# A change to a kernel

A Trainium2 kernel in raw Bass. Each change is traced through the code before it is run; then its result is given, and at the end why.

## The inputs

The reference program's inputs, by name, type and shape:

~~~text
x: float32 [16, 128, 128]
ctx_1024: float32 [16, 128, 128]
L0_attn_gamma1: float32 [128]
L0_attn_beta1: float32 [128]
L0_attn_wq: float32 [128, 16, 8]
L0_attn_wk: float32 [128, 16, 8]
L0_attn_wv: float32 [128, 16, 8]
L0_attn_wo: float32 [16, 8, 128]
L0_attn_w1: float32 [128, 512]
L0_attn_b1: float32 [512]
L0_attn_w2: float32 [512, 128]
L0_attn_b2: float32 [128]
L0_xattn_q_w: float32 [128, 128]
L0_xattn_q_b: float32 [128]
L0_xattn_kv_w: float32 [256, 128]
L0_xattn_kv_b: float32 [256]
L0_xattn_qn_w: float32 [8]
L0_xattn_qn_b: float32 [8]
L0_xattn_kn_w: float32 [8]
L0_xattn_kn_b: float32 [8]
L0_xattn_out_w: float32 [128, 128]
L0_xattn_out_b: float32 [128]
L0_ffn_W1: float32 [8, 128, 512]
L0_ffn_b1: float32 [8, 512]
L0_ffn_W2: float32 [8, 512, 128]
L0_ffn_b2: float32 [8, 128]
~~~

## The kernel

This version passes the check below. Parts that the changes do not touch are left out, as marked.

~~~python
from contextlib import ExitStack
import numpy as np
import concourse.bass as bass
from concourse import mybir
F32 = mybir.dt.float32
BF16 = mybir.dt.bfloat16
I32 = mybir.dt.int32
U32 = mybir.dt.uint32
ALU = mybir.AluOpType
ACT = mybir.ActivationFunctionType
AX = mybir.AxisListType
P = 128
B = 16
H = 16
HD = 8
GB = 4
G = B // GB
W = GB * P
NTOK = B * P
NF = 4
NE = 8
SLOTS = B + NE - 1
ROW = P + 4
STAB = 0.001
LN_EXP = "natural_log_exp_and_others"
NO_TOKEN = 65536.0
TERMS_K = (0, 0, 0, 1, 1, 2)
TERMS_Q = (0, 1, 2, 0, 1, 0)
KROWS = HD * len(TERMS_K)
AHEAD = 3
RING = 4
HALF = 64
CONSTS = ("ident", "center", "mean8", "same_head", "rotate", "cos", "sin", "lower", "ones", "row0")
def constants():
    i = np.arange(P)
    same = (i[:, None] // HD == i[None, :] // HD).astype(np.float32)
    d = i % 64 // 8
    feature = 16 * (i % 8) + 8 * (i // 64) + d
    permute = (i[:, None] == feature[None, :]).astype(np.float32)
    freq = 1.0 / 10000.0 ** (np.arange(0, HD, 2, dtype=np.float32) / HD)
    ang = np.arange(P, dtype=np.float32)[None, :] * freq[d // 2][:, None]
    scale = HD ** -0.5
    rot = np.zeros((P, P), np.float32)
    rot[i[1::2], i[0::2]] = -1.0
    rot[i[0::2], i[1::2]] = 1.0
    row0 = np.zeros((P, P), np.float32)
    row0[0] = 1.0
    mats = {
        "ident": np.eye(P), "center": (np.eye(P) - same / HD) @ permute,
        "mean8": permute.T @ (same / HD) @ permute, "same_head": same, "rotate": permute.T @ rot @ permute, "cos": np.cos(ang) * scale, "sin": np.sin(ang) * scale,
        "lower": (i[:, None] < i[None, :]), "ones": np.ones((P, P)), "row0": row0,
    }
    small = np.zeros((P, 64), np.float32)
    small[:, 0:H] = i[:, None] // HD == np.arange(H)[None, :]
    small[:, 16:16 + NE] = np.arange(NE)[None, :]
    small[:, 32:48] = i[:, None] + P * np.arange(B)[None, :]
    return np.ascontiguousarray(np.concatenate([mats[n].astype(np.float32) for n in CONSTS] + [small], 1))
def decoder_layer(nc, x, ctx_in, attn_w, w1, w2, col_params, row_params, xw, eW1, eb1, eW2, eb2, consts, ones_row,
                  out):
    packed_scr = [nc.dram_tensor(f"{n}_packed_scratch", (2, len(TERMS_K), P // 2, NTOK), BF16).ap() for n in "kq"]
    sorted_scr = nc.dram_tensor("sorted_scratch", (SLOTS * P, ROW), F32).ap()
    out_rows = out.rearrange("b s e -> (b s) e")
    with ExitStack() as ctx:
        def sb(name, shape, dt=F32):
            return ctx.enter_context(nc.sbuf_tensor(name, shape, dt))
        def sem(name):
            return ctx.enter_context(nc.semaphore(name))
        X = sb("X", [P, NTOK])
        N = sb("N", [P, NTOK])
        LNT = sb("LNT", [P, NTOK])
        QP = sb("QP", [P, NTOK])
        KP = sb("KP", [P, NTOK])
        V = sb("V", [P, NTOK])
        ADD = sb("ADD", [P, NTOK])
        CTX = sb("CTX", [P, NTOK])
        KVS = sb("KVS", [P, B, P + H + 4])
        PART = sb("PART", [P, 2, 3, W], BF16)
        QPK = sb("QPK", [P, H // 2, NTOK], BF16)
        KPK = sb("KPK", [P, H // 2, NTOK], BF16)
        EW1 = sb("EW1", [P, NE, NF * P])
        EW2 = sb("EW2", [P, NE, NF, P])
        VAUG = sb("VAUG", [P, B, H, HD + 1])
        EXPS = CTX[:, :].rearrange("p (r w) -> p r w", r=4)
        qpk_f = QPK[:, :, :].rearrange("p i t -> p (i t)").bitcast(F32)
        kpk_f = KPK[:, :, :].rearrange("p i t -> p (i t)").bitcast(F32)
        HT = qpk_f[:, 0:4096].rearrange("p (r c w) -> p r c w", r=2, c=NF)
        CTXT = qpk_f[:, 4096:6144]
        X2 = KVS[:, :, 0:ROW]
        XS = kpk_f[:, 0:SLOTS * ROW].rearrange("p (s r) -> p s r", s=SLOTS)
        XST = qpk_f[:, 0:SLOTS * P]
        HE = kpk_f[:, SLOTS * ROW:SLOTS * ROW + 2 * NF * P].rearrange("p (c t) -> p c t", c=2 * NF)
        C = sb("C", [P, len(CONSTS) * P + 64])
        K = {n: C[:, i * P:(i + 1) * P] for i, n in enumerate(CONSTS)}
        head_mask = C[:, len(CONSTS) * P:len(CONSTS) * P + H]
        expert_no = C[:, len(CONSTS) * P + 16:len(CONSTS) * P + 16 + NE]
        token_no = C[:, len(CONSTS) * P + 32:len(CONSTS) * P + 48]
        WA = sb("WA", [P, 4, P])
        WQ, WK, WV, WO = (WA[:, n, :] for n in range(4))
        W1 = sb("W1", [P, NF * P])
        W2 = sb("W2", [P, NF, P])
        XW = sb("XW", [P, 4, P])
        XWT = sb("XWT", [P, 4, P])
        cols = sb("cols", [P, 18])
        GAMMA, BETA, QB, KB, QNW, QNB, KNW, KNB = (cols[:, i:i + 1] for i in range(8))
        QBC, KBC = cols[:, 16:17], cols[:, 17:18]
# ... lines 106 to 111 left out
        mv = sb("mv", [P, 4, B, 2])
        lnv = sb("lnv", [P, 4, B])
        rstd = sb("rstd", [P, 4, B])
        RD = sb("RD", [P, B, H])
        M = sb("M", [P, RING, H])
        NEGM = sb("NEGM", [H, RING, P], BF16)
# ... lines 118 to 120 left out
        OH = V[:, 0:P].rearrange("p (b e) -> p b e", e=NE)
# ... lines 122 to 127 left out
        XBS = ADD[:, 0:P]
        RES = ADD[:, P:3 * P].rearrange("p (a e) -> p a e", a=2)
        OUTN = ADD[:, 3 * P:4 * P]
# ... lines 131 to 134 left out
        ps = ctx.enter_context(nc.psum_tensor("ps", [P, 8, W], F32))
        def cs(g):
            return slice(g * W, (g + 1) * W)
        def blk(t, b):
            return t[:, b * P:(b + 1) * P]
        def rows_of(t, g):
            return t[:, cs(g)].rearrange("p (b e) -> p b e", b=GB)
        def bank_rows(bank):
            return ps[:, bank, :].rearrange("p (b e) -> p b e", b=GB)
# ... lines 144 to 168 left out
        s_x1b = sem("s_x1b")
# ... lines 170 to 177 left out
        s_aff = [sem("s_aff_k"), sem("s_aff_q")]
        s_hi = [sem("s_hi_k"), sem("s_hi_q")]
        s_r1 = [sem("s_r1_k"), sem("s_r1_q")]
        s_mid = [sem("s_mid_k"), sem("s_mid_q")]
        s_lo = [sem("s_lo_k"), sem("s_lo_q")]
        s_scr = [sem("s_scr_k"), sem("s_scr_q")]
        s_pack = [[sem(f"s_pack_k{g}") for g in range(G)], [sem(f"s_pack_q{g}") for g in range(G)]]
        s_qc = sem("s_qc"); s_rot = sem("s_rot"); s_t1 = sem("s_t1"); s_t2 = sem("s_t2"); s_qh = sem("s_qh")
        s_sm = sem("s_sm"); s_max = sem("s_max")
        s_mT = sem("s_mT"); s_negm = sem("s_negm")
        s_mrow = [sem(f"s_mrow{n}") for n in range(RING)]
        s_sc = sem("s_sc"); s_exp = sem("s_exp"); s_pv = sem("s_pv")
        s_rd2 = sem("s_rd2"); s_on = sem("s_on")
        s_oT = sem("s_oT"); s_oTs = sem("s_oTs"); s_pr = sem("s_pr"); s_y2 = sem("s_y2"); s_x2 = sem("s_x2")
        s_x2id = sem("s_x2id")
        s_rt = sem("s_rt")
        s_oh = sem("s_oh"); s_rank = sem("s_rank")
        s_pos = sem("s_pos"); s_cnt = sem("s_cnt")
        s_fillm = sem("s_fillm"); s_sort = sem("s_sort"); s_xs = sem("s_xs")
        s_xsT = sem("s_xsT"); s_xst = sem("s_xst")
        s_eb2 = sem("s_eb2")
        s_h = sem("s_h"); s_ha = sem("s_ha"); s_hb = sem("s_hb"); s_ye = sem("s_ye")
        s_xb = sem("s_xb"); s_res = sem("s_res"); s_est = sem("s_est"); s_emv = sem("s_emv")
        s_elv = sem("s_elv"); s_ers = sem("s_ers"); s_outn = sem("s_outn")
        s_tokf = sem("s_tokf"); s_tok = sem("s_tok"); s_out = sem("s_out")
        block = ctx.enter_context(nc.Block())
        @block.sync
        def _(sp):
            xv = x.rearrange("b s e -> s b e")
            for g in range(G):
                sp.dma_start(rows_of(X, g), xv[:, g * GB:(g + 1) * GB, :]).then_inc(ld_x[g], 16)
            sp.dma_start(C[:, :], consts).then_inc(ld_const, 16)
            sp.dma_start(cols[:, 0:12], col_params).then_inc(ld_small, 16)
            sp.dma_start(WA[:, :, :], attn_w.rearrange("n e f -> e n f")).then_inc(ld_attn, 16)
            sp.dma_start(W1[:, :], w1).then_inc(ld_ffn, 16)
            sp.dma_start(W2[:, :, :], w2.rearrange("(c p) e -> p c e", p=P)).then_inc(ld_ffn, 16)
            sp.dma_start(rows[:, :, :], row_params[None, :, :].to_broadcast([P, 3, P])).then_inc(ld_rows, 16)
            sp.dma_start(CTX[:, :].rearrange("p (b e) -> p b e", b=B), ctx_in.rearrange("b s e -> s b e")).then_inc(ld_ctx, 16)
            sp.dma_start(XW[:, :, :], xw.rearrange("n o i -> o n i")).then_inc(ld_xw, 16)
            sp.dma_start(EB1[:, :, :], eb1).then_inc(ld_exp, 16)
            sp.dma_start(EW1[:, :, :], eW1.rearrange("e d f -> d e f")).then_inc(ld_exp, 16)
            sp.dma_start(EW2[:, :, :, :], eW2.rearrange("e (c p) d -> p e c d", p=P)).then_inc(ld_exp, 16)
            for r in (KROWS, HALF + KROWS):
                sp.dma_start(KPK[r:r + 1, :, :], ones_row).then_inc(ld_ones, 16)
            for t, (pack, terms) in enumerate(((KPK, TERMS_K), (QPK, TERMS_Q))):
                scr = packed_scr[t]
                for g in range(G):
                    for n in range(3):
                        sp.wait_ge((s_hi, s_mid, s_lo)[n][t], g + 1)
                        for m in [m for m, part in enumerate(terms) if part == n]:
                            sp.dma_start(scr[:, m, :, cs(g)], PART[:, g % 2, n, :]).then_inc(s_scr[t], 16)
                    sp.wait_ge(s_scr[t], 16 * len(terms) * (g + 1))
                    if t == 1 and g == 0:
                        sp.wait_ge(s_kc, G)
                        sp.wait_ge(s_v2, G)
                        sp.wait_ge(s_f2, G)
                    for r in range(2):
                        sp.dma_start(pack[HALF * r:HALF * r + KROWS, :, cs(g)],
                                     scr[r].rearrange("m (d i) s -> (m d) i s", d=HD)[:, :, cs(g)]).then_inc(s_pack[t][g], 16)
            sp.wait_ge(s_qc, G)
            sp.dma_start(EB2, eb2[None, :, :].to_broadcast([P, NE, P])).then_inc(ld_eb2, 16)
            for b in range(B):
                sp.wait_ge(s_negm, b + 1)
                sp.dma_start(QPK[KROWS:HALF + KROWS + 1:HALF, :, b * P:(b + 1) * P],
                             NEGM[:, b % RING, :]).then_inc(s_mrow[b % RING], 16)
            sp.wait_ge(s_sort, 16 * B)
            sp.wait_ge(s_sc, 4 * B)
            sp.dma_start(XS, sorted_scr.rearrange("(s p) r -> p s r", p=P)).then_inc(s_xs, 16)
        @block.tensor
        def _(pe):
            mm = nc.tensor.matmul
            def transposes(bank, src, g, done, k=GB):
                for j in range(k):
                    last = nc.tensor.transpose(ps[:, bank, j * P:(j + 1) * P], blk(src, g * GB + j), K["ident"])
                last.then_inc(done, 1)
            pe.wait_ge(ld_const, 16)
            def norm_T(n):
                for g in range(G):
                    pe.wait_ge(s_norm[n], g + 1)
                    if g >= 2:
                        pe.wait_ge(s_lnT[n], g - 1)
                    transposes(g % 2, N, g, s_nT[n])
# ... lines 260 to 315 left out
            def ffn1(g):
                pe.wait_ge(s_lnT[1], g + 1)
                for c in range(NF):
                    if g >= 1:
                        pe.wait_ge(s_g1, NF * (g - 1) + c + 1)
                    mm(ps[:, 4 + c, :], W1[:, c * P:(c + 1) * P], LNT[:, cs(g)], start=True, stop=True).then_inc(s_f1, 1)
            def ffn2(g):
                pe.wait_ge(s_g1, NF * (g + 1))
                if g == 0:
                    pe.wait_ge(s_add, G)
                if g >= 2:
                    pe.wait_ge(s_g2, g - 1)
                for j in range(GB):
                    o = ps[:, 2 + g % 2, j * P:(j + 1) * P]
                    for c in range(NF):
                        mm(o, HT[:, g % 2, c, j * P:(j + 1) * P], W2[:, c, :], start=(c == 0), stop=False)
                    last = mm(o, K["row0"], rows[:, 0, :], start=False, stop=True)
                last.then_inc(s_f2, 1)
# ... lines 334 to 354 left out
            for g in range(G):
# ... lines 356 to 361 left out
                if g == 0:
                    pe.wait_ge(s_xwt, 2)
                mm(ps[:, 2 + g % 2, :], XWT[:, 1, :], CTXT[:, cs(g)], start=True, stop=True).then_inc(s_kc, 1)
                if g == 0:
                    pe.wait_ge(s_g1, NF * G)
# ... lines 367 to 372 left out
                if g >= 2:
                    pe.wait_ge(s_lv[0], g - 1)
                mm(ps[:, 6 + g % 2, :], K["mean8"], QP[:, cs(g)], start=True, stop=True).then_inc(s_var[0], 1)
            pe.wait_ge(s_cTs, G)
            norm_T(2)
            for g in range(G):
# ... lines 379 to 381 left out
                if g >= 2:
                    pe.wait_ge(s_n8[1], g - 1)
                mm(ps[:, 2 + g % 2, :], XWT[:, 0, :], LNT[:, cs(g)], start=True, stop=True).then_inc(s_qc, 1)
                pe.wait_ge(s_sq[1], g + 1)
                if g == 0:
                    pe.wait_ge(s_lv[0], G)
                if g >= 2:
                    pe.wait_ge(s_lv[1], g - 1)
                mm(ps[:, 6 + g % 2, :], K["mean8"], QP[:, cs(g)], start=True, stop=True).then_inc(s_var[1], 1)
            for g in range(G):
                pe.wait_ge(s_aff[1], g + 1)
                if g == 0:
                    pe.wait_ge(s_vaug, G)
                if g >= 2:
                    pe.wait_ge(s_t2, g - 1)
                mm(ps[:, 4 + g % 2, :], K["rotate"], V[:, cs(g)], start=True, stop=True).then_inc(s_rot, 1)
            def unit(u):
                b, r = divmod(u, 4)
                return b, r % 2, r // 2
            def scores_for_max(u):
                b, par, half = unit(u)
                if u % (4 * GB) == 0:
                    pe.wait_ge(s_pack[0][b // GB], 32)
                    pe.wait_ge(s_pack[1][b // GB], 32)
                if u == 0:
                    pe.wait_ge(s_lnT[2], G)
                if u >= 2:
                    pe.wait_ge(s_max, u - 1)
                t = slice(b * P, (b + 1) * P)
                for j in range(4):
                    last = mm(ps[:, u % 2, j * P:(j + 1) * P], QPK[HALF * par:HALF * par + KROWS, 4 * half + j, t],
                              KPK[HALF * par:HALF * par + KROWS, 4 * half + j, t], start=True, stop=True)
                last.then_inc(s_sm, 1)
            def max_T(b):
                pe.wait_ge(s_max, 4 * (b + 1))
                if b == 0:
                    pe.wait_ge(s_lv[1], G)
                if b >= 1:
                    pe.wait_ge(s_negm, b)
                nc.tensor.transpose(ps[0:H, 7, 0:P], M[:, b % RING, :], K["ident"]).then_inc(s_mT, 1)
            def scores(u):
                b, par, half = unit(u)
                if u % 4 == 0:
                    pe.wait_ge(s_mrow[b % RING], 16 * (b // RING + 1))
                if u == 0:
                    pe.wait_ge(ld_ones, 32)
                    pe.wait_ge(s_n8[1], G)
                    pe.wait_ge(s_t2, G)
                if u >= 3:
                    pe.wait_ge(s_exp, u - 2)
                t = slice(b * P, (b + 1) * P)
                for j in range(4):
                    last = mm(ps[:, 2 + u % 3, j * P:(j + 1) * P], KPK[HALF * par:HALF * par + KROWS + 1, 4 * half + j, t],
                              QPK[HALF * par:HALF * par + KROWS + 1, 4 * half + j, t], start=True, stop=True)
                last.then_inc(s_sc, 1)
            def times_v(u):
                b, par, half = unit(u)
                pe.wait_ge(s_exp, u + 1)
                if u % 4 == 0 and b >= 2:
                    pe.wait_ge(s_on, b - 1)
                if u == 0:
                    pe.wait_ge(s_vaug, G)
                for j in range(4):
                    h = 2 * (4 * half + j) + par
                    last = mm(ps[:, 5 + b % 2, h * 9:h * 9 + 9], EXPS[:, u % 4, j * P:(j + 1) * P], VAUG[:, b, h, :],
                              start=True, stop=True)
                last.then_inc(s_pv, 1)
            for b in range(AHEAD):
                for r in range(4):
                    scores_for_max(4 * b + r)
                max_T(b)
            for u in range(4 * B):
                b, r = divmod(u, 4)
                scores(u)
                if b + AHEAD < B:
                    scores_for_max(u + 4 * AHEAD)
                if u >= 2:
                    times_v(u - 2)
                if r == 0 and 1 <= b and b + AHEAD - 1 < B:
                    max_T(b + AHEAD - 1)
            times_v(4 * B - 2)
            times_v(4 * B - 1)
            for g in range(G):
                pe.wait_ge(s_on, GB * (g + 1))
                if g == 0:
                    pe.wait_ge(s_max, 4 * B)
                    pe.wait_ge(s_exp, 4 * B)
                if g >= 2:
                    pe.wait_ge(s_oTs, g - 1)
                transposes(g % 2, KP, g, s_oT)
            for g in range(G):
                pe.wait_ge(s_oTs, g + 1)
                if g >= 2:
                    pe.wait_ge(s_y2, g - 1)
                for j in range(GB):
                    last = mm(ps[:, 2 + g % 2, j * P:(j + 1) * P], blk(QP, g * GB + j), XWT[:, 3, :], start=True, stop=True)
                last.then_inc(s_pr, 1)
            pe.wait_ge(s_oh, 1)
            pe.wait_ge(s_negm, B)
            oh = OH[:, :, :].rearrange("p b e -> p (b e)")
            mm(ps[:, 7, 0:P], K["lower"], oh, start=True, stop=True)
            mm(ps[:, 7, P:2 * P], K["ones"], oh, start=True, stop=True).then_inc(s_rank, 1)
            pe.wait_ge(s_xs, 16)
            pe.wait_ge(s_oTs, G)
            for n in range((SLOTS + 3) // 4):
                if n >= 2:
                    pe.wait_ge(s_xst, n - 1)
                k = min(4, SLOTS - 4 * n)
                for j in range(k):
                    last = nc.tensor.transpose(ps[:, n % 2, j * P:(j + 1) * P], XS[:, 4 * n + j, 0:P], K["ident"])
                last.then_inc(s_xsT, 1)
            pe.wait_ge(s_xst, (SLOTS + 3) // 4)
            pe.wait_ge(s_y2, G)
            pe.sem_inc(s_ye, 1)
            pe.wait_ge(ld_exp, 16 * 3)
            reg = [pe.value_load(cnti[0:1, 1, h:h + 1], min_val=0, max_val=SLOTS) for h in range(NE + 1)]
            for h in range(NE):
                with pe.Fori(reg[h], reg[h + 1]) as t:
                    pe.wait_ge(s_hb, t + 1)
                    pe.wait_ge(s_ha, t + 1)
                    for c in range(2 * NF):
                        e = (h + c // NF) % NE
                        last = mm(ps[:, c // NF, (c % NF) * P:(c % NF + 1) * P], EW1[:, e, (c % NF) * P:(c % NF + 1) * P],
                                  XST[:, bass.ds(t * P, P)], start=True, stop=True)
                    last.then_inc(s_h, 1)
# ... lines 507 to 514 left out
        def _(act):
            A = nc.scalar.activation
            def inv_std(n, g, eps):
                act.wait_ge(s_mv[n], g + 1)
                b = slice(g * GB, (g + 1) * GB)
                A(lnv[:, n, b], mv[:, n, b, 1], ACT.Ln, bias=eps).then_inc(s_lnv[n], 1)
                act.wait_ge(s_lnv[n], g + 1)
                A(rstd[:, n, b], lnv[:, n, b], ACT.Exp, scale=-0.5).then_inc(s_rstd[n], 1)
            nc.scalar.preload_act_table_set(LN_EXP)
            for g in range(G):
                inv_std(0, g, 1e-6)
            def affine_T(n):
                for g in range(G):
                    act.wait_ge(s_nT[n], g + 1)
                    A(LNT[:, cs(g)], ps[:, g % 2, :], ACT.Identity, bias=BETA, scale=GAMMA).then_inc(s_lnT[n], 1)
            act.wait_ge(ld_small, 16)
            affine_T(0)
            for g in range(G):
                act.wait_ge(s_kv, 2 * g + 2)
                nc.scalar.copy(V[:, cs(g)], ps[:, 5 + 2 * (g % 2), :]).then_inc(s_v, 1)
            for g in range(G):
                act.wait_ge(s_attT, g + 1)
                nc.scalar.copy(QP[:, cs(g)], ps[:, g % 2, :]).then_inc(s_attTs, 1)
            for g in range(G):
                inv_std(1, g, 1e-6)
            affine_T(1)
            for g in range(G + 1):
                if g < G:
                    for c in range(NF):
                        act.wait_ge(s_f1, NF * g + c + 1)
                        if g >= 2 and c == 0:
                            act.wait_ge(s_f2, g - 1)
                        A(HT[:, g % 2, c, :], ps[:, 4 + c, :], ACT.Gelu, bias=B1C[:, c:c + 1]).then_inc(s_g1, 1)
                if g >= 1:
                    act.wait_ge(s_f2, g)
                    A(LNT[:, cs(g - 1)], ps[:, 2 + (g - 1) % 2, :], ACT.Gelu).then_inc(s_g2, 1)
            act.wait_ge(s_prep, 1)
            nc.scalar.copy(XWT[:, :, :].rearrange("p n e -> p (n e)"), ps[:, 7, :]).then_inc(s_xwt, 1)
            nc.scalar.copy(cols[:, 16:18], ps[:, 6, 0:2]).then_inc(s_xwt, 1)
            nc.scalar.preload_act_table_set(LN_EXP)
            for g in range(G):
                act.wait_ge(s_cT, g + 1)
                nc.scalar.copy(CTXT[:, cs(g)], ps[:, g % 2, :]).then_inc(s_cTs, 1)
            def square(t, g, done_mm, bias):
                act.wait_ge(done_mm, g + 1)
                if t == 1:
                    act.wait_ge(s_lo[0], g + 1)
                A(QP[:, cs(g)], ps[:, 2 + g % 2, :], ACT.Square, bias=bias).then_inc(s_sq[t], 1)
            def head_inv_std(t, g):
                act.wait_ge(s_var[t], g + 1)
                A(KP[:, cs(g)], ps[:, 6 + g % 2, :], ACT.Ln, bias=1e-6).then_inc(s_lv[t], 1)
                act.wait_ge(s_lv[t], g + 1)
                A(KP[:, cs(g)], KP[:, cs(g)], ACT.Exp, scale=-0.5).then_inc(s_rs[t], 1)
            def parts(t, g, src, rest):
                act.wait_ge((s_aff[0], s_qh)[t], g + 1)
                if g >= 2:
                    act.wait_ge(s_scr[t], 16 * len(TERMS_K) * (g - 1))
                if t == 1 and g < 2:
                    act.wait_ge(s_scr[0], 16 * len(TERMS_K) * G)
                nc.scalar.copy(PART[:, g % 2, 0, :], src[:, cs(g)]).then_inc(s_hi[t], 1)
                act.wait_ge(s_r1[t], g + 1)
                nc.scalar.copy(PART[:, g % 2, 1, :], rest[:, cs(g)]).then_inc(s_mid[t], 1)
            for g in range(G + 1):
                if g < G:
# ... lines 579 to 584 left out
            for g in range(G):
                act.wait_ge(s_nT[2], g + 1)
                nc.scalar.copy(LNT[:, cs(g)], ps[:, g % 2, :]).then_inc(s_lnT[2], 1)
            for g in range(G):
                square(1, g, s_qc, QBC)
                head_inv_std(1, g)
            for g in range(G):
                parts(1, g, ADD, KP)
            def negate_max(b):
                act.wait_ge(s_mT, b + 1)
                if b >= RING:
                    act.wait_ge(s_mrow[b % RING], 16 * (b // RING))
                A(NEGM[:, b % RING, :], ps[0:H, 7, 0:P], ACT.Copy, scale=-1.0).then_inc(s_negm, 1)
            for b in range(AHEAD):
                negate_max(b)
            for u in range(4 * B):
                b, r = divmod(u, 4)
                act.wait_ge(s_sc, u + 1)
                if u >= 4:
                    act.wait_ge(s_pv, u - 3)
                A(EXPS[:, u % 4, :], ps[:, 2 + u % 3, :], ACT.Exp).then_inc(s_exp, 1)
                if r == 0 and 1 <= b and b + AHEAD - 1 < B:
                    negate_max(b + AHEAD - 1)
            for g in range(G):
                act.wait_ge(s_oT, g + 1)
                nc.scalar.copy(QP[:, cs(g)], ps[:, g % 2, :]).then_inc(s_oTs, 1)
            for g in range(G):
                act.wait_ge(s_y2, g + 1)
                b = slice(g * GB, (g + 1) * GB)
                A(lnv[:, 3, b], mv[:, 3, b, 1], ACT.Ln, bias=1e-5).then_inc(s_elv, 1)
                act.wait_ge(s_elv, g + 1)
                A(rstd[:, 3, b], lnv[:, 3, b], ACT.Exp, scale=-0.5).then_inc(s_ers, 1)
            for n in range((SLOTS + 3) // 4):
                act.wait_ge(s_xsT, n + 1)
                k = min(4, SLOTS - 4 * n)
                nc.scalar.copy(XST[:, 4 * n * P:(4 * n + k) * P], ps[:, n % 2, 0:k * P]).then_inc(s_xst, 1)
            act.wait_ge(s_cnt, 1)
            nc.scalar.preload_act_table_set(LN_EXP)
            act.sem_inc(s_ha, 1)
            act.wait_ge(ld_exp, 16 * 3)
            reg = [act.value_load(cnti[0:1, 1, h:h + 1], min_val=0, max_val=SLOTS) for h in range(NE + 1)]
            for h in range(NE):
                with act.Fori(reg[h], reg[h + 1]) as t:
                    act.wait_ge(s_h, t + 1)
# ... lines 629 to 632 left out
                    act.wait_ge(s_emv, t + 1)
                    A(emv[:, 2:3], emv[:, 1:2], ACT.Ln, bias=1e-5).then_inc(s_elv, 1)
                    act.wait_ge(s_elv, t + G + 1)
                    A(emv[:, 3:4], emv[:, 2:3], ACT.Exp, scale=-0.5).then_inc(s_ers, 1)
        @block.vector
        def _(dve):
            ts, tt, stt = nc.vector.tensor_scalar, nc.vector.tensor_tensor, nc.vector.scalar_tensor_tensor
            n_st = [0]
            def mean_var(src, n, g, done):
                for j in range(GB):
                    b = g * GB + j
                    nc.vector.bn_stats(st[:, b, :], src(b)).then_inc(s_st, 1)
                    n_st[0] += 1
                for j in range(GB):
                    b = g * GB + j
                    dve.wait_ge(s_st, n_st[0] - GB + 1 + j)
                    last = nc.vector.bn_aggr(mv[:, n, b, :], st[:, b, :])
                last.then_inc(done, 1)
            def normalise(dst, src, n, g, ready, done):
                dve.wait_ge(ready, g + 1)
                for j in range(GB):
                    b = g * GB + j
                    last = ts(dst(b), src(b), mv[:, n, b, 0:1], rstd[:, n, b:b + 1], ALU.subtract, ALU.mult)
                last.then_inc(done, 1)
# ... lines 657 to 661 left out
            for g in range(G):
                dve.wait_ge(s_q, g + 1)
                ts(QP[:, cs(g)], ps[:, 2 + g % 2, :], 0.0, STAB, ALU.max, ALU.add).then_inc(s_qp, 1)
                dve.wait_ge(s_kv, 2 * g + 1)
                ts(KP[:, cs(g)], ps[:, 4 + 2 * (g % 2), :], 0.0, STAB, ALU.max, ALU.add).then_inc(s_kp, 1)
            dve.wait_ge(ld_const, 16)
            for g in range(G):
# ... lines 669 to 673 left out
            for g in range(G):
                dve.wait_ge(s_num, g + 1)
                for i in range(2):
                    o = ps[:, 4 + 2 * (g % 2) + i, :].rearrange("p (b e) -> p b e", b=2)
                    b = slice(g * GB + 2 * i, g * GB + 2 * i + 2)
                    nc.vector.reciprocal(RD[:, b, :], o[:, :, P:P + H]).then_inc(s_rd1, 1)
                for j in range(GB):
                    b = g * GB + j
# ... lines 682 to 686 left out
            for g in range(G):
                dve.wait_ge(s_ao, g + 1)
                tt(ADD[:, cs(g)], ps[:, 2 + g % 2, :], X[:, cs(g)], ALU.add).then_inc(s_add, 1)
                dve.wait_ge(s_add, g + 1)
                mean_var(lambda b: blk(ADD, b), 1, g, s_mv[1])
            for g in range(G):
                normalise(lambda b: blk(N, b), lambda b: blk(ADD, b), 1, g, s_rstd[1], s_norm[1])
            for g in range(G):
                dve.wait_ge(s_g2, g + 1)
                dve.wait_ge(s_2x, g + 1)
                tt(LNT[:, cs(g)], LNT[:, cs(g)], X[:, cs(g)], ALU.add).then_inc(s_y, 1)
                dve.wait_ge(s_y, g + 1)
                mean_var(lambda b: blk(LNT, b), 2, g, s_mv[2])
            def head_norm(t, g, bias):
                dve.wait_ge(s_rs[t], g + 1)
                stt(out=V[:, cs(g)], in0=ps[:, 2 + g % 2, :], scalar=bias, in1=KP[:, cs(g)],
                    op0=ALU.add, op1=ALU.mult).then_inc(s_n8[t], 1)
            dve.wait_ge(s_va1, 1)
            dve.wait_ge(ld_rows, 16)
            dve.wait_ge(s_xwt, 2)
# ... lines 707 to 718 left out
            for g in range(G):
                dve.wait_ge(s_rot, g + 1)
                tt(QP[:, cs(g)].rearrange("p (b s) -> p b s", b=GB), bank_rows(4 + g % 2),
                   K["sin"][:, None, :].to_broadcast([P, GB, P]), ALU.mult).then_inc(s_t2, 1)
                dve.wait_ge(s_t1, g + 1)
                dve.wait_ge(s_t2, g + 1)
                tt(ADD[:, cs(g)], ADD[:, cs(g)], QP[:, cs(g)], ALU.add).then_inc(s_qh, 1)
            def maxima(u):
                b, r = divmod(u, 4)
                par, half = r % 2, r // 2
                dve.wait_ge(s_sm, u + 1)
                if r == 0 and b >= RING:
                    dve.wait_ge(s_mT, b - RING + 1)
                c = par * 8 + half * 4
                nc.vector.tensor_reduce(M[:, b % RING, c:c + 4], bank_rows(u % 2), AX.X, ALU.max).then_inc(s_max, 1)
            def attention_rows(b):
                dve.wait_ge(s_pv, 4 * (b + 1))
                o = ps[:, 5 + b % 2, 0:H * 9].rearrange("p (h d) -> p h d", d=9)
                nc.vector.reciprocal(RD[:, b, :], o[:, :, HD]).then_inc(s_rd2, 1)
                dve.wait_ge(s_rd2, b + 1)
                tt(blk(KP, b).rearrange("p (h d) -> p h d", d=HD), o[:, :, 0:HD],
                   RD[:, b, :][:, :, None].to_broadcast([P, H, HD]), ALU.mult).then_inc(s_on, 1)
            for u in range(4 * AHEAD):
                maxima(u)
            for u in range(4 * B):
                b, r = divmod(u, 4)
                if u + 4 * AHEAD < 4 * B:
                    maxima(u + 4 * AHEAD)
                if r == 2 and b >= 1:
                    attention_rows(b - 1)
            attention_rows(B - 1)
            for g in range(G):
                dve.wait_ge(s_pr, g + 1)
                dve.wait_ge(s_x1b, g + 1)
                tt(N[:, cs(g)], ps[:, 2 + g % 2, :], X[:, cs(g)], ALU.add).then_inc(s_y, 1)
                dve.wait_ge(s_y, G + g + 1)
                mean_var(lambda b: blk(N, b), 3, g, s_y2)
            dve.wait_ge(s_x2id, 1)
            for g in range(G):
                normalise(lambda b: X2[:, b, 0:P], lambda b: blk(N, b), 3, g, s_ers, s_x2)
            steps = [0]
            def step(ins):
                steps[0] += 1
                ins.then_inc(s_rt, 1)
                dve.wait_ge(s_rt, steps[0])
            dve.wait_ge(s_x2, G)
            SUM, MAG, NEAR, UP, NEG, HH = (rt[:, i, :] for i in range(6))
            step(tt(SUM, X2[:, :, 0], X2[:, :, 1], ALU.add))
            step(stt(out=MAG, in0=SUM, scalar=-1.0, in1=SUM, op0=ALU.mult, op1=ALU.max))
            step(nc.vector.tensor_copy(rti[:, 0, :], MAG))
            step(nc.vector.tensor_copy(NEAR, rti[:, 0, :]))
            step(tt(UP, NEAR, MAG, ALU.is_gt))
# ... lines 771 to 798 left out
            step(nc.vector.tensor_copy(starts[:, 0, 1:NE + 1], cnt[:, c, :]))
            nc.vector.tensor_copy(cnti[:, 1, :], starts[:, 0, :]).then_inc(s_cnt, 1)
            step(ts(starts[:, 1, :], starts[:, 0, :], float(P), None, ALU.mult))
            step(tt(rank[:, :, :], ps[:, 7, 0:P].rearrange("p (b e) -> p b e", e=NE),
# ... lines 803 to 805 left out
            step(nc.vector.tensor_reduce(HH, rank[:, :, :], AX.X, ALU.add))
            nc.vector.tensor_copy(posu[:, :], HH).then_inc(s_pos, 1)
            dve.wait_ge(ld_exp, 16 * 3)
            dve.wait_ge(s_cnt, 1)
# ... lines 810 to 812 left out
            for h in range(NE):
                with dve.Fori(reg[h], reg[h + 1]) as t:
# ... lines 815 to 820 left out
                    dve.wait_ge(s_xb, t + 1)
                    stt(out=RES[:, 0, :], in0=ps[:, 2, 0:P], scalar=0.5, in1=XBS[:, :], op0=ALU.mult, op1=ALU.add).then_inc(s_res, 1)
                    dve.wait_ge(s_res, t + 2)
                    nc.vector.bn_stats(est[:, :], RES[:, 0, :]).then_inc(s_est, 1)
                    dve.wait_ge(s_cnt, 1)
                    dve.wait_ge(s_est, t + 1)
                    nc.vector.bn_aggr(emv[:, 0:2], est[:, :]).then_inc(s_emv, 1)
                    dve.wait_ge(s_ers, t + G + 1)
                    dve.wait_ge(s_out, t * 16 + 16)
                    ts(OUTN[:, :], RES[:, 0, :], emv[:, 0:1], emv[:, 3:4], ALU.subtract, ALU.mult).then_inc(s_outn, 1)
        @block.gpsimd
        def _(pool):
            ts, tt = nc.gpsimd.tensor_scalar, nc.gpsimd.tensor_tensor
            nc.gpsimd.memset(VAUG[:, :, :, :], 1.0).then_inc(s_va1, 1)
            nc.gpsimd.memset(fill[:, 0:P], 0.0).then_inc(s_fillm, 1)
            nc.gpsimd.memset(fill[:, P:ROW], NO_TOKEN).then_inc(s_fillm, 1)
            pool.wait_ge(s_fillm, 2)
            pool.dma_start(sorted_scr.rearrange("(s p) r -> p s r", p=P),
                           fill[:, None, :].to_broadcast([P, SLOTS, ROW])).then_inc(s_out, 16)
            for g in range(G):
                pool.wait_ge(s_add, g + 1)
                tt(X[:, cs(g)], X[:, cs(g)], ADD[:, cs(g)], ALU.add).then_inc(s_2x, 1)
            def low(t, g, src, rest):
                pool.wait_ge(s_hi[t], g + 1)
                tt(rest[:, cs(g)], src[:, cs(g)], PART[:, g % 2, 0, :], ALU.subtract).then_inc(s_r1[t], 1)
                pool.wait_ge(s_mid[t], g + 1)
                tt(PART[:, g % 2, 2, :], rest[:, cs(g)], PART[:, g % 2, 1, :], ALU.subtract).then_inc(s_lo[t], 1)
            for g in range(G):
                pool.wait_ge(s_n8[0], g + 1)
                ts(V[:, cs(g)], V[:, cs(g)], KNW, KNB, ALU.mult, ALU.add).then_inc(s_aff[0], 1)
                low(0, g, V, QP)
            for g in range(G):
                pool.wait_ge(s_norm[2], g + 1)
                tt(rows_of(X, g), rows_of(N, g), rows[:, 2, :][:, None, :].to_broadcast([P, GB, P]), ALU.add).then_inc(s_x1b, 1)
            for g in range(G):
                pool.wait_ge(s_n8[1], g + 1)
                ts(V[:, cs(g)], V[:, cs(g)], QNW, QNB, ALU.mult, ALU.add).then_inc(s_aff[1], 1)
                pool.wait_ge(s_aff[1], g + 1)
                tt(rows_of(ADD, g), rows_of(V, g), K["cos"][:, None, :].to_broadcast([P, GB, P]), ALU.mult).then_inc(s_t1, 1)
            for g in range(G):
                low(1, g, ADD, KP)
            pool.wait_ge(s_att, G)
            pool.wait_ge(s_num, G)
            nc.gpsimd.tensor_copy(X2[:, :, P:ROW], token_no[:, :, None].to_broadcast([P, B, ROW - P])).then_inc(s_x2id, 1)
            pool.wait_ge(ld_eb2, 16)
            pool.wait_ge(s_qc, G)
            tt(EB2P[:, 0:NE - 1, :], EB2[:, 0:NE - 1, :], EB2[:, 1:NE, :], ALU.add)
            tt(EB2P[:, NE - 1, :], EB2[:, NE - 1, :], EB2[:, 0, :], ALU.add).then_inc(s_eb2, 1)
            pool.wait_ge(s_eb2, 1)
            ts(EB2P[:, :, :], EB2P[:, :, :], 0.5, 1.0, ALU.mult, ALU.mult).then_inc(s_eb2, 1)
            pool.wait_ge(s_pos, 1)
            pool.wait_ge(s_x2, G)
            pool.wait_ge(s_out, 16)
            for b in range(B):
                pool.indirect_dma_start(sorted_scr, bass.IndirectOffsetOnAxis(ap=posu[:, b:b + 1], axis=0),
                                        X2[:, b, :], None).then_inc(s_sort, 16)
            pool.wait_ge(s_xs, 16)
            pool.wait_ge(s_cnt, 1)
# ... lines 879 to 881 left out
            for h in range(NE):
                with pool.Fori(reg[h], reg[h + 1]) as t:
                    pool.wait_ge(s_res, t + 1)
                    pool.wait_ge(s_h, t + 1)
                    tt(XBS[:, :], XS[:, bass.ds(t, 1), 0:P].rearrange("p a e -> p (a e)"), EB2P[:, h, :], ALU.add).then_inc(s_xb, 1)
                    pool.wait_ge(s_out, t * 16 + 16)
                    nc.gpsimd.tensor_copy(tok_u[:, :], XS[:, bass.ds(t, 1), P:P + 1].rearrange("p a e -> p (a e)")).then_inc(s_tok, 1)
                    pool.wait_ge(s_cnt, 1)
                    pool.wait_ge(s_tok, t + 1)
# ... lines 891 to 895 left out
def kernel(**inputs):
# ... lines 897 to 903 left out
    def give(name, v):
        arrays[name] = v = _np.ascontiguousarray(v)
        args.append(nc.dram_tensor(name, v.shape, _mybir.dt.from_np(v.dtype), kind="ExternalInput").ap())
    def per_unit(v):
        return _np.moveaxis(v.reshape(v.shape[:-1] + (NF, P)), -1, 0)
    def per_head(v):
        return _np.tile(_np.repeat(v, 8), 2)
    give("in_x_dram", a["x"])
    give("in_ctx_dram", a["ctx_1024"])
    give("in_attn_w_dram", _np.stack([a["L0_attn_wq"].reshape(P, P), a["L0_attn_wk"].reshape(P, P),
                                      a["L0_attn_wv"].reshape(P, P), a["L0_attn_wo"].reshape(P, P)]))
    give("in_w1_dram", a["L0_attn_w1"])
    give("in_w2_dram", a["L0_attn_w2"])
    kv_b = a["L0_xattn_kv_b"]
    give("in_col_params_dram", _np.stack(
        [a["L0_attn_gamma1"], a["L0_attn_beta1"], a["L0_xattn_q_b"], kv_b[:P]]
        + [per_head(a[f"L0_xattn_{n}"]) for n in ("qn_w", "qn_b", "kn_w", "kn_b")]
        + list(a["L0_attn_b1"].reshape(NF, P)), 1))
    give("in_row_params_dram", _np.stack([a["L0_attn_b2"], kv_b[P:], a["L0_xattn_out_b"]]))
    kv_w = a["L0_xattn_kv_w"]
    give("in_xw_dram", _np.stack([a["L0_xattn_q_w"], kv_w[:P], kv_w[P:], a["L0_xattn_out_w"]]))
    give("in_eW1_dram", a["L0_ffn_W1"])
    give("in_eb1_dram", per_unit(a["L0_ffn_b1"]))
    give("in_eW2_dram", a["L0_ffn_W2"])
    give("in_eb2_dram", a["L0_ffn_b2"])
    give("in_constants_dram", constants())
    give("in_ones_dram", _np.ones((1, H // 2, NTOK), _mybir.dt.np(BF16)))
    args.append(nc.dram_tensor("out_0_dram", (B, P, P), F32, kind="ExternalOutput").ap())
    decoder_layer(nc, *args)
    r = _run(nc, [arrays], core_ids=[0])
    return r.results[0]["out_0_dram"]
~~~

## The check

Each version is built for the chip and then run in the instruction-level simulator with its race detector on. The run must end, and the outputs must be finite and agree with the reference within bounds. A version can fail by a data race, a semaphore race, a deadlock, NaN or inf, wrong values, a read of memory that it has not written, or a refusal by the build. The simulator fills memory that was never written with NaN and refuses most reads of bytes that still belong to an earlier tile.

## Change 1, to the kernel above

~~~diff
--- before.py
+++ after.py
@@ -29,6 +29,7 @@
 KROWS = HD * len(TERMS_K)
 AHEAD = 3
 RING = 4
+TILE = 32
 HALF = 64
 CONSTS = ("ident", "center", "mean8", "same_head", "rotate", "cos", "sin", "lower", "ones", "row0")
 def constants():
@@ -79,7 +80,9 @@
         KPK = sb("KPK", [P, H // 2, NTOK], BF16)
         EW1 = sb("EW1", [P, NE, NF * P])
         EW2 = sb("EW2", [P, NE, NF, P])
-        VAUG = sb("VAUG", [P, B, H, HD + 1])
+        VA = sb("VA", [P, B * H * (HD + 1) + TILE])
+        VAUG = VA[:, 0:B * H * (HD + 1)].rearrange("p (b h d) -> p b h d", b=B, h=H)
+        OT = V[:, 0:2 * W].rearrange("p (r w) -> p r w", r=2)
         EXPS = CTX[:, :].rearrange("p (r w) -> p r w", r=4)
         qpk_f = QPK[:, :, :].rearrange("p i t -> p (i t)").bitcast(F32)
         kpk_f = KPK[:, :, :].rearrange("p i t -> p (i t)").bitcast(F32)
@@ -187,6 +190,7 @@
         s_mT = sem("s_mT"); s_negm = sem("s_negm")
         s_mrow = [sem(f"s_mrow{n}") for n in range(RING)]
         s_sc = sem("s_sc"); s_exp = sem("s_exp"); s_pv = sem("s_pv")
+        s_otc = sem("s_otc"); s_otT = sem("s_otT")
         s_rd2 = sem("s_rd2"); s_on = sem("s_on")
         s_oT = sem("s_oT"); s_oTs = sem("s_oTs"); s_pr = sem("s_pr"); s_y2 = sem("s_y2"); s_x2 = sem("s_x2")
         s_x2id = sem("s_x2id")
@@ -427,25 +431,47 @@
                     pe.wait_ge(ld_ones, 32)
                     pe.wait_ge(s_n8[1], G)
                     pe.wait_ge(s_t2, G)
-                if u >= 3:
-                    pe.wait_ge(s_exp, u - 2)
+                if u >= 2:
+                    pe.wait_ge(s_exp, u - 1)
                 t = slice(b * P, (b + 1) * P)
                 for j in range(4):
-                    last = mm(ps[:, 2 + u % 3, j * P:(j + 1) * P], KPK[HALF * par:HALF * par + KROWS + 1, 4 * half + j, t],
+                    last = mm(ps[:, 2 + u % 2, j * P:(j + 1) * P], KPK[HALF * par:HALF * par + KROWS + 1, 4 * half + j, t],
                               QPK[HALF * par:HALF * par + KROWS + 1, 4 * half + j, t], start=True, stop=True)
                 last.then_inc(s_sc, 1)
             def times_v(u):
                 b, par, half = unit(u)
                 pe.wait_ge(s_exp, u + 1)
                 if u % 4 == 0 and b >= 2:
-                    pe.wait_ge(s_on, b - 1)
+                    pe.wait_ge(s_otc, b - 1)
                 if u == 0:
                     pe.wait_ge(s_vaug, G)
                 for j in range(4):
-                    h = 2 * (4 * half + j) + par
-                    last = mm(ps[:, 5 + b % 2, h * 9:h * 9 + 9], EXPS[:, u % 4, j * P:(j + 1) * P], VAUG[:, b, h, :],
-                              start=True, stop=True)
+                    c = (b * H + 2 * (4 * half + j) + par) * (HD + 1)
+                    last = mm(ps[TILE * (u % 4):TILE * (u % 4 + 1), 5 + b % 2, j * P:(j + 1) * P], VA[:, c:c + TILE],
+                              EXPS[:, u % 4, j * P:(j + 1) * P], start=True, stop=True)
                 last.then_inc(s_pv, 1)
+            def results_T(b):
+                pe.wait_ge(s_otc, b + 1)
+                if b == 0:
+                    pe.wait_ge(s_t2, G)
+                if b >= 1:
+                    pe.wait_ge(s_on, b)
+                if b >= GB + 1 and b % GB == 0:
+                    pe.wait_ge(s_oTs, b // GB)
+                if b >= GB + 1 and b % GB == 1:
+                    pe.wait_ge(s_y, G + b // GB)
+                for j in range(4):
+                    last = nc.tensor.transpose(ps[:, 4, j * P:(j + 1) * P], OT[:, b % 2, j * P:(j + 1) * P], K["ident"])
+                last.then_inc(s_otT, 1)
+            def rows_T(g):
+                pe.wait_ge(s_on, GB * (g + 1))
+                transposes(4, KP, g, s_oT)
+            def project(g):
+                pe.wait_ge(s_oTs, g + 1)
+                pe.wait_ge(s_on, min(GB * (g + 1) + 1, B))
+                for j in range(GB):
+                    last = mm(ps[:, 4, j * P:(j + 1) * P], blk(QP, g * GB + j), XWT[:, 3, :], start=True, stop=True)
+                last.then_inc(s_pr, 1)
             for b in range(AHEAD):
                 for r in range(4):
                     scores_for_max(4 * b + r)
@@ -459,30 +485,24 @@
                     times_v(u - 2)
                 if r == 0 and 1 <= b and b + AHEAD - 1 < B:
                     max_T(b + AHEAD - 1)
+                if r == 1 and b > GB and b % GB == 1:
+                    rows_T(b // GB - 1)
+                if r == 1 and b > GB and b % GB == 2:
+                    project(b // GB - 1)
+                if r == 3 and b >= 1:
+                    results_T(b - 1)
             times_v(4 * B - 2)
             times_v(4 * B - 1)
-            for g in range(G):
-                pe.wait_ge(s_on, GB * (g + 1))
-                if g == 0:
-                    pe.wait_ge(s_max, 4 * B)
-                    pe.wait_ge(s_exp, 4 * B)
-                if g >= 2:
-                    pe.wait_ge(s_oTs, g - 1)
-                transposes(g % 2, KP, g, s_oT)
-            for g in range(G):
-                pe.wait_ge(s_oTs, g + 1)
-                if g >= 2:
-                    pe.wait_ge(s_y2, g - 1)
-                for j in range(GB):
-                    last = mm(ps[:, 2 + g % 2, j * P:(j + 1) * P], blk(QP, g * GB + j), XWT[:, 3, :], start=True, stop=True)
-                last.then_inc(s_pr, 1)
+            results_T(B - 1)
+            rows_T(G - 1)
+            project(G - 1)
             pe.wait_ge(s_oh, 1)
             pe.wait_ge(s_negm, B)
             oh = OH[:, :, :].rearrange("p b e -> p (b e)")
             mm(ps[:, 7, 0:P], K["lower"], oh, start=True, stop=True)
             mm(ps[:, 7, P:2 * P], K["ones"], oh, start=True, stop=True).then_inc(s_rank, 1)
             pe.wait_ge(s_xs, 16)
-            pe.wait_ge(s_oTs, G)
+            pe.wait_ge(s_max, 4 * B)
             for n in range((SLOTS + 3) // 4):
                 if n >= 2:
                     pe.wait_ge(s_xst, n - 1)
@@ -491,7 +511,7 @@
                     last = nc.tensor.transpose(ps[:, n % 2, j * P:(j + 1) * P], XS[:, 4 * n + j, 0:P], K["ident"])
                 last.then_inc(s_xsT, 1)
             pe.wait_ge(s_xst, (SLOTS + 3) // 4)
-            pe.wait_ge(s_y2, G)
+            pe.wait_ge(s_exp, 4 * B)
             pe.sem_inc(s_ye, 1)
             pe.wait_ge(ld_exp, 16 * 3)
             reg = [pe.value_load(cnti[0:1, 1, h:h + 1], min_val=0, max_val=SLOTS) for h in range(NE + 1)]
@@ -597,23 +617,29 @@
                 A(NEGM[:, b % RING, :], ps[0:H, 7, 0:P], ACT.Copy, scale=-1.0).then_inc(s_negm, 1)
             for b in range(AHEAD):
                 negate_max(b)
+            def copy_oT(g):
+                act.wait_ge(s_oT, g + 1)
+                nc.scalar.copy(QP[:, cs(g)], ps[:, 4, :]).then_inc(s_oTs, 1)
+            def inv_std_x2(g):
+                act.wait_ge(s_y2, g + 1)
+                b = slice(g * GB, (g + 1) * GB)
+                A(lnv[:, 3, b], mv[:, 3, b, 1], ACT.Ln, bias=1e-5).then_inc(s_elv, 1)
+                act.wait_ge(s_elv, g + 1)
+                A(rstd[:, 3, b], lnv[:, 3, b], ACT.Exp, scale=-0.5).then_inc(s_ers, 1)
             for u in range(4 * B):
                 b, r = divmod(u, 4)
                 act.wait_ge(s_sc, u + 1)
                 if u >= 4:
                     act.wait_ge(s_pv, u - 3)
-                A(EXPS[:, u % 4, :], ps[:, 2 + u % 3, :], ACT.Exp).then_inc(s_exp, 1)
+                A(EXPS[:, u % 4, :], ps[:, 2 + u % 2, :], ACT.Exp).then_inc(s_exp, 1)
                 if r == 0 and 1 <= b and b + AHEAD - 1 < B:
                     negate_max(b + AHEAD - 1)
-            for g in range(G):
-                act.wait_ge(s_oT, g + 1)
-                nc.scalar.copy(QP[:, cs(g)], ps[:, g % 2, :]).then_inc(s_oTs, 1)
-            for g in range(G):
-                act.wait_ge(s_y2, g + 1)
-                b = slice(g * GB, (g + 1) * GB)
-                A(lnv[:, 3, b], mv[:, 3, b, 1], ACT.Ln, bias=1e-5).then_inc(s_elv, 1)
-                act.wait_ge(s_elv, g + 1)
-                A(rstd[:, 3, b], lnv[:, 3, b], ACT.Exp, scale=-0.5).then_inc(s_ers, 1)
+                if r == 1 and b > GB and b % GB == 1:
+                    copy_oT(b // GB - 1)
+                if r == 1 and b > GB and b % GB == 3:
+                    inv_std_x2(b // GB - 1)
+            copy_oT(G - 1)
+            inv_std_x2(G - 1)
             for n in range((SLOTS + 3) // 4):
                 act.wait_ge(s_xsT, n + 1)
                 k = min(4, SLOTS - 4 * n)
@@ -731,31 +757,47 @@
                     dve.wait_ge(s_mT, b - RING + 1)
                 c = par * 8 + half * 4
                 nc.vector.tensor_reduce(M[:, b % RING, c:c + 4], bank_rows(u % 2), AX.X, ALU.max).then_inc(s_max, 1)
+            def copy_results(b):
+                dve.wait_ge(s_pv, 4 * (b + 1))
+                if b >= 2:
+                    dve.wait_ge(s_otT, b - 1)
+                nc.vector.tensor_copy(OT[:, b % 2, :], ps[:, 5 + b % 2, :]).then_inc(s_otc, 1)
             def attention_rows(b):
-                dve.wait_ge(s_pv, 4 * (b + 1))
-                o = ps[:, 5 + b % 2, 0:H * 9].rearrange("p (h d) -> p h d", d=9)
+                dve.wait_ge(s_otT, b + 1)
+                o = ps[:, 4, :].rearrange("p (h d) -> p h d", h=H)
                 nc.vector.reciprocal(RD[:, b, :], o[:, :, HD]).then_inc(s_rd2, 1)
                 dve.wait_ge(s_rd2, b + 1)
                 tt(blk(KP, b).rearrange("p (h d) -> p h d", d=HD), o[:, :, 0:HD],
                    RD[:, b, :][:, :, None].to_broadcast([P, H, HD]), ALU.mult).then_inc(s_on, 1)
+            def add_x1(g):
+                dve.wait_ge(s_pr, g + 1)
+                dve.wait_ge(s_x1b, g + 1)
+                tt(N[:, cs(g)], ps[:, 4, :], X[:, cs(g)], ALU.add).then_inc(s_y, 1)
+                dve.wait_ge(s_y, G + g + 1)
+                mean_var(lambda b: blk(N, b), 3, g, s_y2)
+            def normalise_x2(g):
+                if g == 0:
+                    dve.wait_ge(s_x2id, 1)
+                normalise(lambda b: X2[:, b, 0:P], lambda b: blk(N, b), 3, g, s_ers, s_x2)
             for u in range(4 * AHEAD):
                 maxima(u)
             for u in range(4 * B):
                 b, r = divmod(u, 4)
                 if u + 4 * AHEAD < 4 * B:
                     maxima(u + 4 * AHEAD)
+                if r == 0 and b >= 2:
+                    attention_rows(b - 2)
+                if r == 2 and b > GB and b % GB == 2:
+                    add_x1(b // GB - 1)
+                if r == 2 and b > GB and b % GB == 3:
+                    normalise_x2(b // GB - 1)
                 if r == 2 and b >= 1:
-                    attention_rows(b - 1)
+                    copy_results(b - 1)
+            attention_rows(B - 2)
+            copy_results(B - 1)
             attention_rows(B - 1)
-            for g in range(G):
-                dve.wait_ge(s_pr, g + 1)
-                dve.wait_ge(s_x1b, g + 1)
-                tt(N[:, cs(g)], ps[:, 2 + g % 2, :], X[:, cs(g)], ALU.add).then_inc(s_y, 1)
-                dve.wait_ge(s_y, G + g + 1)
-                mean_var(lambda b: blk(N, b), 3, g, s_y2)
-            dve.wait_ge(s_x2id, 1)
-            for g in range(G):
-                normalise(lambda b: X2[:, b, 0:P], lambda b: blk(N, b), 3, g, s_ers, s_x2)
+            add_x1(G - 1)
+            normalise_x2(G - 1)
             steps = [0]
             def step(ins):
                 steps[0] += 1
@@ -831,7 +873,7 @@
         @block.gpsimd
         def _(pool):
             ts, tt = nc.gpsimd.tensor_scalar, nc.gpsimd.tensor_tensor
-            nc.gpsimd.memset(VAUG[:, :, :, :], 1.0).then_inc(s_va1, 1)
+            nc.gpsimd.memset(VA[:, :], 1.0).then_inc(s_va1, 1)
             nc.gpsimd.memset(fill[:, 0:P], 0.0).then_inc(s_fillm, 1)
             nc.gpsimd.memset(fill[:, P:ROW], NO_TOKEN).then_inc(s_fillm, 1)
             pool.wait_ge(s_fillm, 2)
@@ -921,7 +963,10 @@
         + list(a["L0_attn_b1"].reshape(NF, P)), 1))
     give("in_row_params_dram", _np.stack([a["L0_attn_b2"], kv_b[P:], a["L0_xattn_out_b"]]))
     kv_w = a["L0_xattn_kv_w"]
-    give("in_xw_dram", _np.stack([a["L0_xattn_q_w"], kv_w[:P], kv_w[P:], a["L0_xattn_out_w"]]))
+    place = _np.arange(H)
+    head = 8 * (place % 4 // 2) + 2 * (place // 4) + place % 2
+    out_w = a["L0_xattn_out_w"].reshape(P, H, HD)[:, head].reshape(P, P)
+    give("in_xw_dram", _np.stack([a["L0_xattn_q_w"], kv_w[:P], kv_w[P:], out_w]))
     give("in_eW1_dram", a["L0_ffn_W1"])
     give("in_eb1_dram", per_unit(a["L0_ffn_b1"]))
     give("in_eW2_dram", a["L0_ffn_W2"])
~~~

### Trace

1. Diff in order.
- `TILE = 32`. `VAUG` becomes a view of `VA`, 2304 + 32 columns. `OT` is a view of `V[:, 0:1024]`. New `s_otc`, `s_otT`.
- PE `scores`: banks 2 to 4 become 2 and 3. `times_v`: stationary `VA[:, c:c+32]`, output at partitions 32·(u%4), bank 5 + b%2.
- PE `results_T`, `rows_T`, `project`: all in bank 4, called inside the loop. Tail waits become `s_max` and `s_exp`.
- ACT `copy_oT` and `inv_std_x2` move into the loop.
- DVE `copy_results`, `add_x1`, `normalise_x2` are new or moved; `attention_rows` reads bank 4.
- Pool memsets all of `VA`. The host permutes the inner axis of `out_w`.

2. Are the 32 stationary columns all written? The last c is (15·16+15)·9 = 2295, ending at 2327, inside 2336. Columns past 2304 hold the memset 1.0, and u = 0 waits `s_vaug` at G, so all blocks have been filled. Growth is 128 bytes per partition; the full SBUF sum cannot be formed from the printed lines.

3. Is the column tile legal and does it keep its data? For r = 0..3 the output starts at partition 0, 32, 64, 96 with M = 32. The Trainium skill's PSUM page says `first_mm` clears bits, not data, over the bank and the quadrants written. Every matmul here has start and stop, so nothing accumulates and j = 0 data survives j = 1. Rows 9 to 31 are products with other heads' finite values; nothing later reads them as results.

4. Does the head order match? After transposing, column j·128 + 32r + d holds the output for tile r. The h = 16 view gives place = 4j + r and width 32. The head is 2·(4·(r//2)+j) + r%2 = 8·(r//2) + 2j + r%2. The host formula at place%4 = r, place//4 = j gives the same. Denominator index `HD` = 8 is the ones column. The printed projection agrees.

5. Who else holds `V` when `OT` is first written? Its readers are rotate on PE and cos on Pool; DVE waited `s_rot` and `s_t1` to G before the attention loop. Slot reuse: `copy_results(2)` waits `s_otT` ≥ 1. `OH` in the same bytes is written after `attention_rows(15)`, which waited `s_otT` ≥ 16. Closed.

6. Early writes to `QP`, `N`, `X2`. ACT passed `s_qh` for every group in `parts(1, g)`, after DVE's last `QP` reads. `add_x1(g)` waits `s_x1b` for Pool's read of `N`, and `s_pr` comes later on PE than its transposes of `N`. `normalise_x2(0)` waits `s_x2id`, itself after `s_att` and `s_num`. These hold.

7. Score banks: `scores(u)` waits `s_exp` ≥ u-1, so exp(u-2), the previous reader of that bank, is complete. u = 2 needs 1, u = 63 needs 62. Banks 5 and 6: `times_v(8)`, b = 2, waits `s_otc` ≥ 1, so bank 5 has been copied.

8. Deadlock? At b = 5: DVE `attention_rows(3)` at (5,0) needs `results_T(3)` from PE (4,3). PE `rows_T(0)` at (5,1) needs `s_on` ≥ 4, met there. ACT `copy_oT(0)` follows at (5,1). PE `results_T(4)` at (5,3) needs `s_otc` ≥ 5, given at DVE (5,2). `project(0)` at (6,1) needs `s_oTs` 1 and `s_on` 5; `add_x1(0)` at DVE (6,2) precedes `results_T(5)` at (6,3). Tail: `results_T(15)`, `rows_T(3)`, `project(3)` match DVE and ACT order, with min(17,16) = 16. No cycle appears.

9. Bank 4 reuse, in PE order: `results_T(3)`, `rows_T(0)`, `results_T(4)`, `project(0)`, `results_T(5)`. After `rows_T(0)` the reader is ACT, `nc.scalar.copy(QP[:, cs(g)], ps[:, 4, :])`, which signals `s_oTs`. Does `results_T(4)` wait for it? The guard is `if b >= GB + 1 and b % GB == 0`. For b = 4, 4 ≥ 5 is false, so no `s_oTs` wait is issued. Its only active waits are `s_otc` ≥ 5 and `s_on` ≥ 4. For b = 8 and 12 the guard is true, with `s_oTs` ≥ 2 and 3.

10. Can another wait stand in? ACT issues exp(21), making `s_exp` 22, then `copy_oT(0)`, then exp(22). PE reaches `results_T(4)` in trip u = 23. There `scores(23)` waits `s_exp` ≥ 22 and `times_v(21)` waits `s_exp` ≥ 22. Both are met by exp(21), before the copy; exp(22), value 23, would have covered it but is not required.

11. Through DVE: `copy_results(4)` waits `s_pv` ≥ 20 and `s_otT` ≥ 3. `times_v(19)` needs only `s_exp` 20. `attention_rows(3)` gives `s_on` 4 before `rows_T(0)` even starts. `maxima` up to 34 depend on PE and on `s_mT`, which is PE's own signal. `max_T(7)` at PE (5,0) waits `s_negm` ≥ 7, given by `negate_max(6)` at ACT (4,0). `scores(20)` waits a max-row DMA whose negation also lies before the copy. None of these orders `copy_oT(0)` before `results_T(4)`; `project(0)` waits `s_oTs` only later.

12. The consequence is an ACT read and a PE write of bank 4, same partitions and columns, unordered. The PSUM page says the hardware does not arbitrate: TensorE writing while ScalarE reads the same bank and quadrant raises a collision. If PE finishes early, QP group 0 could instead receive raw results of block 4. The missing order exists on every schedule, though an actual overlap depends on timing.

13. Remaining reuse: `results_T(5)`, (9), (13) wait `s_y` ≥ 5, 6, 7, covering `add_x1`. `rows_T(g)` follows `s_on` of its last block. `project(g)` waits the next block's `s_on`, and the final `rows_T` and `project` are ordered by `s_on` 16 and `s_oTs` 4. The tail transposes into banks 0 and 1 wait `s_max` 64. Only b = 4 is open.

14. Weighing: layout, buffers and progress hold in the printed code. The one fault is the boundary trip of the `s_oTs` guard, leaving bank 4 shared without order between `copy_oT(0)` and `results_T(4)`. The forecast is a data race; wrong values would be only its secondary form.

Verdict before the run: it fails with a data race (chance of passing: 5 in 100).

### Result

The version failed with a data race.

~~~text
PsumBankConflict: PSUM bank conflict (core 0): PE WRITE(ps) and the earlier Activation READ(ps) both use PSUM bank 4, partitions 0-31, and nothing orders them: the earlier instruction is Activation instruction #141 and engine PE is only synchronized with Activation instructions through #140.
Prior Instruction I-2596 : ACT TensorCopy wait:S[s_oT]>=1 out=[dt.float32@QP_set:[[2048, 128], [1, 512]]] in=[dt.float32@ps_set+2048:[[4096, 128], [1, 512]]]  update:S[s_oTs]++1
Current Instruction I-1145 :  PE Matmult wait:S[s_on]>=4 out=[dt.float32@ps_set+2048:[[4096, 128], [1, 128]]] in=[dt.float32@C_set:[[1344, 128], [1, 128]], dt.float32@V_set:[[2048, 128], [1, 128]]] start_tensor_calc=True stop_tensor_calc=True is_transpose=True tile_size=(128, 128) tile_position=(0, 0) 
  Fi
~~~

## Trying a fix

Step 9 found this fault. PE Matmult I-1145, waiting `s_on` >= 4, is the bank 4 transpose in `results_T(4)`; the earlier ACT read I-2596, waiting `s_oT` >= 1, is `copy_oT(0)`. The guard must admit b = 4, giving `s_oTs` >= 1; the `s_y` guard already admits b = 5.

~~~diff
--- before.py
+++ after.py
@@ -457,5 +457,5 @@
                 if b >= 1:
                     pe.wait_ge(s_on, b)
-                if b >= GB + 1 and b % GB == 0:
+                if b >= GB and b % GB == 0:
                     pe.wait_ge(s_oTs, b // GB)
                 if b >= GB + 1 and b % GB == 1:
~~~

With b = 4 admitted, `results_T(4)` waits for `copy_oT(0)` and bank 4 has no open reader; b = 8 and 12 are unchanged. No cycle is added: `rows_T(0)` precedes the wait in PE order, and ACT reaches the copy right after exp(21), whose scores are already issued. What remains is a hidden second fault, such as a buffer aliased in left-out lines or the SBUF total. The printed orders hold, so passing is likely. Chance of passing: 88 in 100.

The patched version passed the check.

The run confirms that the one guard was the open order and that the added wait brings no deadlock; the patched version was not run on a chip. The patch cures the fault. It gives up only the unsafe overlap of `results_T(4)` with `copy_oT(0)` and keeps the whole change. A wait on `s_oTs` at the end of `rows_T` would also order the pair, but would hold PE earlier.

## Why change 1 failed

The rule is in the Trainium skill's PSUM page: two engines on one bank and quadrant need an order, because the hardware raises `PSUM_COLLISION` without arbitrating. A chip is exposed whenever they overlap, and an early PE write can also replace data before it is copied (not run). Before the change, the tail alternated banks with `g % 2`, and its `if g >= 2:` wait on `s_oTs` began at the first reuse.

The trace in hindsight. Step 9 decided it by evaluating the guard at the boundary trip; steps 10 and 11 hold in showing that no other wait stands in. Step 5 rests partly on left-out lines, where `OH` is written. The pass of the patched version under the same check supports steps 5 to 8 and 13, on slot reuse, early writes, bank reuse and progress, within the simulator, and the value check supports the head order of step 4. The overwritten QP group of step 12 was not run. No second fault showed.

To carry over. When several producers are moved into one shared PSUM bank inside a loop, list its writers and readers in order and evaluate each guarded wait at the first trip where that reader exists, here b = `GB`.
